# A change to a kernel

A Trainium2 kernel in Tile for eight cores. Each change is traced through the code before it is run; then its result is given, and at the end why.

## The inputs

From the reference program:

~~~python
kernel_name = 'mk_conv_seq_d1_conv_nhwc256_f00ea6'
~~~

The reference program's inputs, by name, type and shape, before any split over the cores:

~~~text
x: bfloat16 [16, 64, 64, 256]
L0_conv_qkv_w: bfloat16 [256, 768]
L0_conv_qkv_b: bfloat16 [768]
L0_conv_proj_w: bfloat16 [256, 256]
L0_conv_proj_b: bfloat16 [256]
L0_conv_n1_w: bfloat16 [256]
L0_conv_n1_b: bfloat16 [256]
L0_conv_n2_w: bfloat16 [256]
L0_conv_n2_b: bfloat16 [256]
L0_conv_mlp_w1: bfloat16 [256, 512]
L0_conv_mlp_b1: bfloat16 [512]
L0_conv_mlp_w2: bfloat16 [512, 256]
L0_conv_mlp_b2: bfloat16 [256]
~~~

## The kernel

This version passes the check below.

~~~python
import numpy as np
import concourse.bass as bass
import concourse.tile as tile
from concourse import mybir
from concourse.libnrt import ArmIdentity
from concourse.kernels.custom_comms.operand import get_peer_info
BF = mybir.dt.bfloat16
F32 = mybir.dt.float32
U16 = mybir.dt.uint16
ACT = mybir.ActivationFunctionType
ALU = mybir.AluOpType
POOL = mybir.EngineType.Pool
SP = mybir.EngineType.SP
NARM = 512
Q0 = [0, 9, 18, 27, 36, 45, 54]
QN = [9, 9, 9, 9, 9, 9, 10]
K0 = [0, 8, 17, 26, 35, 44, 53]
GROUPS = [[0, 1, 2, 3], [4, 5, 6]]
STYPE = [0, 1, 1, 1, 1, 1, 2]
SCALE = 32 ** -0.5
BIG = -30000.0
def input_shard_spec():
    return {"x": (("core_a", "core_b", "hbm"), None, None, None)}
def _rel(s, i):
    return min(max(i - 1, 0), 61) - K0[s]
def _mask_tables():
    left = np.zeros((128, 128), np.float32)
    for r in range(9):
        for a in range(11):
            for b in range(11):
                if not (r <= a <= r + 2):
                    left[r, a * 11 + b] = BIG
                if not (r <= b <= r + 2):
                    left[9 + r, a * 11 + b] = BIG
    offs = {}
    cols = []
    o = 0
    for ty, s in ((0, 0), (1, 1), (2, 6)):
        for gi, g in enumerate(GROUPS):
            offs[(ty, gi)] = o
            for blk in g:
                for i in range(Q0[s], Q0[s] + QN[s]):
                    for j in range(Q0[blk], Q0[blk] + QN[blk]):
                        v = np.zeros(32, np.float32)
                        v[_rel(s, i)] = 1.0
                        v[9 + _rel(blk, j)] = 1.0
                        cols.append(v)
                        o += 1
    right = np.stack(cols, axis=1)
    l4 = np.zeros((128, 128), np.float32)
    r4 = np.zeros((128, o), np.float32)
    for g in range(4):
        l4[32 * g:32 * g + 32] = left[:32]
        r4[32 * g:32 * g + 32] = right
    return l4, r4, offs, o
def kernel(tc, ins, outs):
    nc = tc.nc
    I = {k.replace("L0_conv_", ""): v for k, v in ins.items()}
    x2d = I["x"].rearrange("b h w c -> (b h w) c")
    out2d = outs[0].rearrange("b h w c -> (b h w) c")
    l4, r4, moffs, mtot = _mask_tables()
    l4_d = nc.inline_tensor(l4, name="mask_left")
    r4_d = nc.inline_tensor(r4, name="mask_right")
    eye_d = nc.inline_tensor(np.eye(128, dtype=np.float32), name="eye128")
    log2pa = {}
    for k in range(NARM):
        a = ArmIdentity(k, n=NARM)
        log2pa[(a.node_id_4, a.logical)] = a.pa
    from contextlib import ExitStack
    es = ExitStack()
    with es:
        sb = lambda name, bufs: es.enter_context(tc.sbuf_pool(name=name, bufs=bufs))
        es.enter_context(tc.manual_schedule(engines={mybir.EngineType.Activation, mybir.EngineType.PE}))
        cp = sb("const", 1)
        xp = sb("xp", 16)
        hp = sb("hp", 3)
        h2p = sb("h2p", 4)
        qkp = sb("qkp", 2)
        wp_ = sb("wp_", 2)
        vp = sb("vp", 2)
        pp = sb("pp", 2)
        rp = sb("rp", 2)
        tp = sb("tp", 2)
        gp = sb("gp", 4)
        op = sb("op", 2)
        sp = sb("sp", 2)
        psS = es.enter_context(tc.psum_pool(name="psS", bufs=1))
        psO = es.enter_context(tc.psum_pool(name="psO", bufs=1))
        psW = es.enter_context(tc.psum_pool(name="psW", bufs=2))
        S = psS.tile([128, 4, 512], F32, name="S", tag="S")
        xT = [[xp.tile([128, 2, 512], BF, name=f"xT{i}_{j}", tag="xT") for j in range(8)] for i in range(2)]
        def load(img):
            for j in range(8):
                nc.sync.dma_start_transpose(xT[img][j][:], x2d[img * 4096 + j * 512: img * 4096 + (j + 1) * 512, :])
        def const(shape, dt, name):
            return cp.tile(shape, dt, name=name)
        wqkv_raw = gp.tile([128, 2, 768], BF, name="wqkv_raw", tag="G")
        w1_raw = gp.tile([128, 2, 512], BF, name="w1_raw", tag="G")
        wqkv = const([128, 2, 768], BF, "wqkv")
        wp = const([128, 2, 256], BF, "wp")
        w1 = const([128, 2, 512], BF, "w1")
        w2 = const([128, 4, 256], BF, "w2")
        vecs = const([128, 18], BF, "vecs")
        vecf = const([128, 18], F32, "vecf")
        b1c = const([128, 4], BF, "b1c")
        b2b = const([128, 2, 256], BF, "b2b")
        ident = const([128, 128], BF, "ident")
        ml = const([128, 128], BF, "ml")
        mr = const([128, mtot], BF, "mr")
        ones = const([128, 32], BF, "ones")
        qkb = const([128, 2], F32, "qkb")
        pbe = const([128, 2], F32, "pbe")
        b1e = const([128, 4], F32, "b1e")
        vbb = const([128, 2], BF, "vbb")
        SET = "natural_log_exp_and_others"
        def load(img, js):
            for j in js:
                nc.sync.dma_start_transpose(xT[img][j][:], x2d[img * 4096 + j * 512: img * 4096 + (j + 1) * 512, :])
        load(0, range(2))
        nc.scalar.preload_act_table_set(SET)
        with nc.allow_non_contiguous_dma("small vectors"):
            vec = lambda nm, c, n: nc.gpsimd.dma_start(vecs[:, c:c + n], I[nm].rearrange("(m p) -> p m", p=128))
            nc.sync.dma_start(wqkv_raw[:], I["qkv_w"].rearrange("(k p) m -> p k m", p=128))
            vec("n1_w", 0, 2)
            vec("n1_b", 2, 2)
            vec("qkv_b", 8, 6)
            load(0, range(2, 4))
            nc.gpsimd.dma_start(ml[:], l4_d[:])
            nc.gpsimd.dma_start(mr[:], r4_d[:])
            load(0, range(4, 8))
            vec("n2_w", 4, 2)
            vec("n2_b", 6, 2)
            vec("proj_b", 14, 2)
            nc.gpsimd.dma_start(ident[:], eye_d[:])
            nc.sync.dma_start(wp[:], I["proj_w"].rearrange("(k p) m -> p k m", p=128))
            nc.sync.dma_start(w1_raw[:], I["mlp_w1"].rearrange("(k p) m -> p k m", p=128))
            nc.sync.dma_start(w2[:], I["mlp_w2"].rearrange("(k p) m -> p k m", p=128))
            nc.sync.dma_start(b1c[:], I["mlp_b1"].rearrange("(m p) -> p m", p=128))
            for t in range(2):
                nc.sync.dma_start(b2b[:, t, :], I["mlp_b2"][:].partition_broadcast(128))
        load(1, range(8))
        nc.vector.memset(ones[:], 1.0)
        def fold0():
            nc.vector.tensor_copy(vecf[:, 0:4], vecs[:, 0:4])
            nc.vector.tensor_copy(vecf[:, 8:14], vecs[:, 8:14])
            for k in range(2):
                nc.vector.tensor_scalar(wqkv[:, k, :], wqkv_raw[:, k, :], vecf[:, k:k + 1], None, op0=ALU.mult)
        def fold_bias(dst, w, m, src, add):
            pb = psW.tile([128, 512], F32, name="pw", tag="w")
            for k in range(2):
                nc.tensor.matmul(pb[:, 0:1], w[:, k, m * 128:(m + 1) * 128], src[k], start=(k == 0), stop=(k == 1))
            nc.vector.tensor_tensor(dst, pb[:, 0:1], add, op=ALU.add)
        def fold1():
            n1b = [vecs[:, 2 + k:3 + k] for k in range(2)]
            for m in range(2):
                fold_bias(qkb[:, m:m + 1], wqkv_raw, m, n1b, vecf[:, 8 + m:9 + m])
            for m in range(2):
                fold_bias(vbb[:, m:m + 1], wqkv_raw, 4 + m, n1b, vecf[:, 12 + m:13 + m])
        def fold2():
            nc.vector.tensor_copy(vecf[:, 4:8], vecs[:, 4:8])
            nc.vector.tensor_copy(vecf[:, 14:16], vecs[:, 14:16])
            for k in range(2):
                nc.vector.tensor_scalar(w1[:, k, :], w1_raw[:, k, :], vecf[:, 4 + k:5 + k], None, op0=ALU.mult)
            for m in range(2):
                fold_bias(pbe[:, m:m + 1], wp, m, [vbb[:, k:k + 1] for k in range(2)], vecf[:, 14 + m:15 + m])
            for m in range(4):
                fold_bias(b1e[:, m:m + 1], w1_raw, m, [vecs[:, 6 + k:7 + k] for k in range(2)], b1c[:, m:m + 1])
        class Asinh:
            def __init__(self, dst, src, before=None, eng=None):
                self.dst, self.src, self.before = dst, src, before
                self.eng = eng or nc.gpsimd
            def prep(self):
                if self.before:
                    self.before()
                self.u = tp.tile([128, 2, 512], F32, name="u", tag="u")
                self.eng.tensor_tensor(self.u[:], self.src[:], self.src[:], op=ALU.mult)
            def p1(self):
                u, x = self.u, self.src
                nc.scalar.activation(u[:], u[:], ACT.Ln, bias=1.0)
                nc.scalar.activation(u[:], u[:], ACT.Exp, scale=0.5)
                sg = tp.tile([128, 2, 512], BF, name="sg", tag="sg")
                nc.vector.tensor_scalar(sg[:].bitcast(U16), x[:].bitcast(U16), 0x7FFF, None, op0=ALU.bitwise_and)
                nc.vector.tensor_tensor(u[:], sg[:], u[:], op=ALU.add)
            def p2(self):
                u, x = self.u, self.src
                sg = tp.tile([128, 2, 512], BF, name="sg", tag="sg")
                d = self.dst
                L = tp.tile([128, 2, 512], BF, name="L", tag="L")
                nc.scalar.activation(L[:], u[:], ACT.Ln)
                nc.vector.tensor_scalar(sg[:].bitcast(U16), x[:].bitcast(U16), 0x8000, 0x3F80, op0=ALU.bitwise_and, op1=ALU.bitwise_or)
                v = lambda t: t[:].rearrange("p k (r c) -> p k r c", c=64)
                self.eng.tensor_tensor(d, v(L), v(sg), op=ALU.mult)
        big = lambda nm: hp.tile([128, 64, 2, 64], BF, name=nm, tag="h")
        h1 = [None, None]
        A = [None, None]
        H2 = {}
        G = {}
        def a1(img, j, eng=None):
            return Asinh(h1[img][:, 8 * j:8 * j + 8].rearrange("p r k c -> p k r c"), xT[img][j], eng=eng)
        def proj(img, j):
            for m in range(2):
                ps = psW.tile([128, 512], F32, name="pw", tag="w")
                for hh in range(2):
                    nc.tensor.matmul(ps[:].rearrange("p (r c) -> p r c", c=64), wp[:, hh, m * 128:(m + 1) * 128],
                                     A[img][:, 8 * j:8 * j + 8, hh, :], start=(hh == 0), stop=(hh == 1))
                xt = xT[img][j]
                nc.vector.scalar_tensor_tensor(xt[:, m, :], ps[:], pbe[:, m:m + 1], xt[:, m, :], op0=ALU.add, op1=ALU.add)
        def a2(img, j):
            H2[img, j] = h = h2p.tile([128, 2, 512], BF, name=f"h2_{img}_{j}", tag="h2")
            return Asinh(h[:].rearrange("p k (r c) -> p k r c", c=64), xT[img][j], before=lambda: proj(img, j))
        def qkv(img, s):
            hv = h1[img]
            Kt = qkp.tile([128, 2, 7, 121], BF, name="Kt", tag="K")
            Qt = qkp.tile([128, 2, 640], BF, name="Qt", tag="Q")
            Vt = vp.tile([128, 7, 256], BF, name="Vt", tag="V")
            Wt = wp_.tile([128, 2, 7, 121], BF, name="Wt", tag="W")
            work = []
            def window(b):
                nc.gpsimd.tensor_copy(Wt[:, :, b, :].rearrange("p k (r c) -> p k r c", c=11),
                                      hv[:, K0[s]:K0[s] + 11, :, K0[b]:K0[b] + 11].rearrange("p r k c -> p k r c"))
            def kproj(hh, b0, nb):
                ps = psW.tile([128, 512], F32, name="pw", tag="w")
                for k in range(2):
                    nc.tensor.matmul(ps[:, :nb * 121], wqkv[:, k, (2 + hh) * 128:(3 + hh) * 128],
                                     Wt[:, k, b0:b0 + nb, :].rearrange("p b t -> p (b t)"), start=(k == 0), stop=(k == 1))
                nc.vector.tensor_copy(Kt[:, hh, b0:b0 + nb, :].rearrange("p b t -> p (b t)"), ps[:, :nb * 121])
            def qproj(hh, r0, nr):
                ps = psW.tile([128, 512], F32, name="pw", tag="w")
                for k in range(2):
                    nc.tensor.matmul(ps[:, :nr * 64].rearrange("p (r c) -> p r c", c=64), wqkv[:, k, hh * 128:(hh + 1) * 128],
                                     hv[:, Q0[s] + r0:Q0[s] + r0 + nr, k, :], start=(k == 0), stop=(k == 1))
                nc.vector.tensor_scalar(Qt[:, hh, r0 * 64:(r0 + nr) * 64], ps[:, :nr * 64], qkb[:, hh:hh + 1], None, op0=ALU.add)
            def vproj(b0, nb):
                ps = psW.tile([128, 512], F32, name="pw", tag="w")
                for b in range(nb):
                    for k in range(2):
                        nc.tensor.matmul(ps[:121, b * 256:(b + 1) * 256], Wt[:, k, b0 + b, :], wqkv[:, k, 512:768], start=(k == 0), stop=(k == 1))
                nc.vector.tensor_copy(Vt[:121, b0:b0 + nb, :], ps[:121, :nb * 256].rearrange("p (b c) -> p b c", b=nb))
            def w4():
                for b in range(7):
                    window(b)
            n2 = QN[s] - 5
            work = [w4,
                    lambda: (qproj(0, 0, 5), qproj(0, 5, n2)),
                    lambda: (qproj(1, 0, 5), qproj(1, 5, n2)),
                    lambda: (kproj(0, 0, 4), kproj(0, 4, 3)),
                    lambda: (vproj(0, 2), vproj(2, 2)),
                    lambda: (vproj(4, 2), vproj(6, 1)),
                    lambda: (kproj(1, 0, 4), kproj(1, 4, 3))]
            return (Qt, Kt, Vt), work
        class HG:
            def __init__(self, img, s, gi, hh, QKV):
                self.img, self.s, self.gi, self.hh = img, s, gi, hh
                self.Qt, self.Kt, self.Vt = QKV
                self.grp = GROUPS[gi]
                self.nr = QN[s]
                self.offs = {}
                o = 0
                for b in self.grp:
                    self.offs[b] = o
                    o += self.nr * QN[b]
                self.n = o
            def scores(self):
                n, nr, hh, offs = self.n, self.nr, self.hh, self.offs
                mo = moffs[(STYPE[self.s], self.gi)]
                Qv = self.Qt[:].rearrange("p h (r c) -> p h r c", c=64)
                for g in range(4):
                    nc.tensor.matmul(S[:121, g, :n], ml[32 * g:32 * g + 18, :121], mr[32 * g:32 * g + 18, mo:mo + n],
                                     start=True, stop=False, tile_position=(32 * g, 0))
                for b in self.grp:
                    w = QN[b]
                    for g in range(4):
                        nc.tensor.matmul(S[:121, g, offs[b]:offs[b] + nr * w],
                                         self.Kt[32 * g:32 * g + 32, hh, b, :],
                                         Qv[32 * g:32 * g + 32, hh, 0:nr, Q0[b]:Q0[b] + w],
                                         start=False, stop=(b == self.grp[-1]), tile_position=(32 * g, 0))
            def exp(self):
                n = self.n
                self.P = P = pp.tile([128, 4, 360], BF, name="P", tag="P")
                nc.scalar.activation(P[:121, :, :n], S[:121, :, :n], ACT.Exp, scale=SCALE)
            def pv(self):
                n, nr, hh, offs, P = self.n, self.nr, self.hh, self.offs, self.P
                self.O = O = psO.tile([128, 512], F32, name="O", tag="O")
                self.D = D = psO.tile([128, 512], F32, name="D", tag="D")
                for g in range(4):
                    nc.tensor.matmul(D[32 * g:32 * g + 32, :n], ones[:121, :32], P[:121, g, :n],
                                     start=True, stop=True, tile_position=(0, 32 * g))
                for b in self.grp:
                    w = QN[b]
                    for g in range(4):
                        nc.tensor.matmul(O[32 * g:32 * g + 32, offs[b]:offs[b] + nr * w],
                                         self.Vt[:121, b, hh * 128 + 32 * g:hh * 128 + 32 * g + 32],
                                         P[:121, g, offs[b]:offs[b] + nr * w],
                                         start=True, stop=True, tile_position=(0, 32 * g))
            def norm(self):
                n, nr, hh, s, O = self.n, self.nr, self.hh, self.s, self.O
                r = rp.tile([128, 360], F32, name="r", tag="r")
                nc.scalar.activation(r[:, :n], self.D[:, :n], ACT.Ln)
                nc.scalar.activation(r[:, :n], r[:, :n], ACT.Exp, scale=-1.0)
                rows = A[self.img][:, Q0[s]:Q0[s] + nr, hh]
                runs = [(0, 4)] if self.gi == 0 else [(4, 2), (6, 1)]
                for b0, nb in runs:
                    w, lo = QN[b0], self.offs[b0]
                    hi = lo + nb * nr * w
                    src = lambda t: t[:, lo:hi].rearrange("p (b r c) -> p b r c", b=nb, c=w)
                    nc.vector.tensor_tensor(rows[:, :, Q0[b0]:Q0[b0] + nb * w].rearrange("p r (b c) -> p b r c", c=w),
                                            src(O), src(r), op=ALU.mult)
        def mlp1(img, j):
            g = gp.tile([128, 4, 512], BF, name="G", tag="G")
            h2 = H2[img, j]
            for m in range(4):
                for k in range(2):
                    nc.tensor.matmul(S[:, m, :], w1[:, k, m * 128:(m + 1) * 128], h2[:, k, :], start=(k == 0), stop=(k == 1))
                nc.scalar.activation(g[:, m, :], S[:, m, :], ACT.Gelu, bias=b1e[:, m:m + 1])
            G[img, j] = g
        def gelu_batch(img, js):
            nc.scalar.preload_act_table_set("gelu_and_others")
            for j in js:
                mlp1(img, j)
            nc.scalar.preload_act_table_set(SET)
        def mlp2(img, j, i):
            g, xt = G[img, j], xT[img][j]
            ps = psW.tile([128, 512], F32, name="pw", tag="w")
            for t in range(2):
                for k in range(4):
                    nc.tensor.matmul(ps[:, t * 256:(t + 1) * 256], g[:, k, i * 256 + t:i * 256 + 256:2], w2[:, k, :], start=(k == 0), stop=False)
                for c in range(2):
                    nc.tensor.matmul(ps[:, t * 256 + c * 128:t * 256 + (c + 1) * 128],
                                     xt[:, c, i * 256 + t:i * 256 + 256:2], ident[:], start=False, stop=(c == 1))
            ot = op.tile([128, 512], BF, name="ot", tag="ot")
            nc.vector.tensor_tensor(ot[:], ps[:], b2b[:].rearrange("p t c -> p (t c)"), op=ALU.add)
            send(img, j * 512 + i * 256, ot)
        def send(img, tok, ot):
            st = sp.tile([128, 7, 512], BF, name="st", tag="st")
            dst = lambda q: out2d[(q * 2 + img) * 4096 + tok:(q * 2 + img) * 4096 + tok + 256, :].rearrange("(p t) c -> p (t c)", t=2)
            with tc.collective(replica_groups=[list(range(8))], shared_outs=[st[:]], sems=1, alternate_barrier_sems=True) as cc:
                sem = cc.sems[0]
                for arm in tc.SwitchCoreId([POOL, SP], n=NARM):
                    r = arm.logical % 8
                    base = arm.logical - r
                    root = log2pa[(arm.node_id_4, base)]
                    if r != 0:
                        pi = get_peer_info(arm.pa, root)
                        cc.remote_dma(st[:, r - 1, :], ot[:], remote_sem=sem, pid=pi.peer_pid,
                                      routing_id=pi.peer_routing_id, dma_engine_mask=pi.peer_dma_mask)
                    else:
                        tot = sum(bin(get_peer_info(log2pa[(arm.node_id_4, base + q)], arm.pa).peer_dma_mask).count("1") for q in range(1, 8))
                        cc.wait_entry_barrier(synchronizes=[st[:]])
                        cc.wait_inc(sem, tot, acquire=[st[:]])
                        nc.sync.dma_start(dst(0), ot[:])
                        for q in range(1, 8):
                            nc.sync.dma_start(dst(q), st[:, q - 1, :])
        class Fill:
            def __init__(self, units):
                self.todo = [*units]
                self.half = False
                self.ready = False
            def step(self):
                if not self.todo:
                    return
                unit = self.todo[0]
                if not self.half:
                    if not self.ready:
                        unit.prep()
                    unit.p1()
                    self.half = True
                    self.ready = False
                    if len(self.todo) > 1:
                        self.todo[1].prep()
                        self.ready = True
                else:
                    unit.p2()
                    self.half = False
                    self.todo.pop(0)
            def add(self, units):
                first = not self.todo
                self.todo += units
                if self.todo and not self.ready and not (self.half and len(self.todo) < 2):
                    self.todo[1 if self.half else 0].prep()
                    self.ready = True
            def drain(self, n=99):
                while self.todo and n:
                    self.step()
                    n -= 1
        fill = Fill([])
        h1[0] = big("h1_0")
        fill.add([a1(0, 0, nc.vector), a1(0, 1, nc.vector)])
        fill.drain(1)
        fold0()
        fold1()
        fill.drain()
        nxt, work = qkv(0, 0)
        for w in work:
            w()
        fill.add([a1(0, 2, nc.vector)])
        fill.drain()
        A[0] = big("A0")
        h1[1] = big("h1_1")
        units = {g: [] for g in range(14)}
        for c in range(3, 16):
            units[c - 3 if c < 9 else c - 4].append((a1, c // 8, c % 8))
        for c in range(6):
            units[1 + c].append((a2, 0, c))
            units[8 + c].append((a2, 1, c))
        units[7] += [(a2, 0, 6), (a2, 0, 7)]
        gelu_after = {4: (0, range(0, 4)), 7: (0, range(4, 8)), 11: (1, range(0, 4)), 13: (1, range(4, 6))}
        prev = None
        cur = [HG(0, 0, gi, hh, nxt) for hh in range(2) for gi in range(2)]
        cur[0].scores()
        pcs = []
        for g in range(14):
            img, s = divmod(g, 7)
            if g == 1:
                fold2()
            if g == 7:
                A[1] = big("A1")
            if g + 1 < 14:
                nxt, work = qkv(*divmod(g + 1, 7))
                work[0]()
                wq = work[1:]
                after = [HG(*divmod(g + 1, 7), gi, hh, nxt) for hh in range(2) for gi in range(2)]
            else:
                wq, after = [], []
            mine = units[g]
            steps = 2 * len(mine)
            quota = -(-len(pcs) // (min([b for b in gelu_after if b >= g]) - g + 1))
            first = 0 if quota > 3 else 1
            for i in range(4):
                hg = cur[i]
                hg.exp()
                if i < 3:
                    cur[i + 1].scores()
                elif after and g not in gelu_after:
                    after[0].scores()
                if prev:
                    prev.norm()
                if i == 0:
                    fill.add([f(a, b) for f, a, b in mine])
                if wq:
                    wq.pop(0)()
                hg.pv()
                prev = hg
                if wq and i < 2:
                    wq.pop(0)()
                if i >= first and pcs and quota > 0:
                    mlp2(*pcs.pop(0))
                    quota -= 1
                fill.drain((steps * (i + 1)) // 4 - (steps * i) // 4)
            cur = after
            if g in gelu_after:
                if g == 13:
                    prev.norm()
                    fill.add([a2(1, 6)])
                im, js = gelu_after[g]
                gelu_batch(im, js)
                pcs += [(im, j, i) for j in js for i in range(2)]
                if after:
                    after[0].scores()
        fill.add([a2(1, 7)])
        while pcs:
            mlp2(*pcs.pop(0))
        fill.drain()
        gelu_batch(1, range(6, 8))
        for j in (6, 7):
            for i in range(2):
                mlp2(1, j, i)
~~~

## The check

Each version is built for the chip and then run in the instruction-level simulator with its race detector on. The run must end, and the outputs must be finite and agree with the reference within bounds. A version can fail by a data race, a semaphore race, a deadlock, NaN or inf, wrong values, a read of memory that it has not written, or a refusal by the build. The simulator fills memory that was never written with NaN and refuses most reads of bytes that still belong to an earlier tile. Tile gives a tile its slot at its first write; tiles of one tag take their slots in the order in which the code first writes them, while other ready work may be reordered; a deadlock over slots is found when the kernel is built.

## Change 1, to the kernel above

~~~diff
--- before.py
+++ after.py
@@ -81,6 +81,7 @@
         pp = sb("pp", 2)
         rp = sb("rp", 2)
         tp = sb("tp", 2)
+        up = sb("up", 3)
         gp = sb("gp", 4)
         op = sb("op", 2)
         sp = sb("sp", 2)
@@ -172,7 +173,7 @@
             def prep(self):
                 if self.before:
                     self.before()
-                self.u = tp.tile([128, 2, 512], F32, name="u", tag="u")
+                self.u = up.tile([128, 2, 512], F32, name="u", tag="u")
                 self.eng.tensor_tensor(self.u[:], self.src[:], self.src[:], op=ALU.mult)
             def p1(self):
                 u, x = self.u, self.src
@@ -309,15 +310,22 @@
             g = gp.tile([128, 4, 512], BF, name="G", tag="G")
             h2 = H2[img, j]
             for m in range(4):
+                if m == 1:
+                    ps = psO.tile([128, 512], F32, name="O", tag="O")
+                elif m == 3:
+                    ps = psO.tile([128, 512], F32, name="D", tag="D")
+                else:
+                    ps = psW.tile([128, 512], F32, name="pw", tag="w")
                 for k in range(2):
-                    nc.tensor.matmul(S[:, m, :], w1[:, k, m * 128:(m + 1) * 128], h2[:, k, :], start=(k == 0), stop=(k == 1))
-                nc.scalar.activation(g[:, m, :], S[:, m, :], ACT.Gelu, bias=b1e[:, m:m + 1])
+                    nc.tensor.matmul(ps[:], w1[:, k, m * 128:(m + 1) * 128], h2[:, k, :], start=(k == 0), stop=(k == 1))
+                nc.scalar.activation(g[:, m, :], ps[:], ACT.Gelu, bias=b1e[:, m:m + 1])
             G[img, j] = g
         def gelu_batch(img, js):
             nc.scalar.preload_act_table_set("gelu_and_others")
             for j in js:
                 mlp1(img, j)
-            nc.scalar.preload_act_table_set(SET)
+            if max(js) < 7 or img == 0:
+                nc.scalar.preload_act_table_set(SET)
         def mlp2(img, j, i):
             g, xt = G[img, j], xT[img][j]
             ps = psW.tile([128, 512], F32, name="pw", tag="w")
@@ -351,59 +359,65 @@
                         for q in range(1, 8):
                             nc.sync.dma_start(dst(q), st[:, q - 1, :])
         class Fill:
-            def __init__(self, units):
-                self.todo = [*units]
-                self.half = False
-                self.ready = False
+            def __init__(self):
+                self.todo, self.pend, self.prepped, self.g = [], None, 0, -1
+            def add(self, g, make):
+                self.todo.append((g, make))
+            def prep_next(self):
+                if self.prepped == 0 and self.todo and self.todo[0][0] <= self.g:
+                    self.todo[0] = (self.todo[0][0], self.todo[0][1]())
+                    self.todo[0][1].prep()
+                    self.prepped = 1
             def step(self):
-                if not self.todo:
-                    return
-                unit = self.todo[0]
-                if not self.half:
-                    if not self.ready:
-                        unit.prep()
-                    unit.p1()
-                    self.half = True
-                    self.ready = False
-                    if len(self.todo) > 1:
-                        self.todo[1].prep()
-                        self.ready = True
-                else:
-                    unit.p2()
-                    self.half = False
-                    self.todo.pop(0)
-            def add(self, units):
-                first = not self.todo
-                self.todo += units
-                if self.todo and not self.ready and not (self.half and len(self.todo) < 2):
-                    self.todo[1 if self.half else 0].prep()
-                    self.ready = True
-            def drain(self, n=99):
-                while self.todo and n:
-                    self.step()
-                    n -= 1
-        fill = Fill([])
+                self.prep_next()
+                unit = self.todo.pop(0)[1]
+                self.prepped = 0
+                unit.p1()
+                self.prep_next()
+                old, self.pend = self.pend, unit
+                return old.p2 if old else lambda: None
+            def flush(self):
+                if self.pend:
+                    self.pend.p2()
+                self.pend = None
+            def run(self, n):
+                for _ in range(n):
+                    self.step()()
+        fill = Fill()
         h1[0] = big("h1_0")
-        fill.add([a1(0, 0, nc.vector), a1(0, 1, nc.vector)])
-        fill.drain(1)
+        for j in range(3):
+            fill.add(-1, lambda j=j: a1(0, j, nc.vector))
+        fill.run(1)
         fold0()
         fold1()
-        fill.drain()
+        fill.run(1)
+        fill.flush()
         nxt, work = qkv(0, 0)
         for w in work:
             w()
-        fill.add([a1(0, 2, nc.vector)])
-        fill.drain()
+        fill.run(1)
+        fill.flush()
         A[0] = big("A0")
         h1[1] = big("h1_1")
-        units = {g: [] for g in range(14)}
-        for c in range(3, 16):
-            units[c - 3 if c < 9 else c - 4].append((a1, c // 8, c % 8))
-        for c in range(6):
-            units[1 + c].append((a2, 0, c))
-            units[8 + c].append((a2, 1, c))
-        units[7] += [(a2, 0, 6), (a2, 0, 7)]
-        gelu_after = {4: (0, range(0, 4)), 7: (0, range(4, 8)), 11: (1, range(0, 4)), 13: (1, range(4, 6))}
+        count = {g: 0 for g in range(16)}
+        def unit(g, early, f, img, j):
+            fill.add(early, lambda: f(img, j))
+            count[g] += 1
+        for g in range(14):
+            if g < 6:
+                unit(g, g - 1, a1, (g + 3) // 8, (g + 3) % 8)
+            if 5 <= g < 12:
+                unit(g, g - 1, a1, 1, g - 4)
+            if 1 <= g < 7:
+                unit(g, g, a2, 0, g - 1)
+            if g == 7:
+                unit(g, g, a2, 0, 6)
+                unit(g, g, a2, 0, 7)
+            if g >= 8:
+                unit(g, g, a2, 1, g - 8)
+        unit(14, 14, a2, 1, 6)
+        unit(15, 14, a2, 1, 7)
+        gelu_after = {4: (0, range(0, 4)), 8: (0, range(4, 8)), 11: (1, range(0, 4))}
         prev = None
         cur = [HG(0, 0, gi, hh, nxt) for hh in range(2) for gi in range(2)]
         cur[0].scores()
@@ -421,10 +435,14 @@
                 after = [HG(*divmod(g + 1, 7), gi, hh, nxt) for hh in range(2) for gi in range(2)]
             else:
                 wq, after = [], []
-            mine = units[g]
-            steps = 2 * len(mine)
-            quota = -(-len(pcs) // (min([b for b in gelu_after if b >= g]) - g + 1))
+            slots = [[], [], [], []]
+            n = count[g]
+            for i in range(n):
+                slots[4 * i // n].append(0)
+                slots[(4 * i + 2) // n if n < 3 else (4 * i + 2) // n].append(1)
+            quota = -(-len(pcs) // (min([b for b in gelu_after if b >= g], default=13) - g + 1))
             first = 0 if quota > 3 else 1
+            p2 = None
             for i in range(4):
                 hg = cur[i]
                 hg.exp()
@@ -435,31 +453,40 @@
                 if prev:
                     prev.norm()
                 if i == 0:
-                    fill.add([f(a, b) for f, a, b in mine])
+                    fill.g = g
+                    fill.prep_next()
                 if wq:
                     wq.pop(0)()
                 hg.pv()
                 prev = hg
                 if wq and i < 2:
                     wq.pop(0)()
+                for kind in slots[i]:
+                    if kind == 0:
+                        p2 = fill.step()
+                    else:
+                        p2()
                 if i >= first and pcs and quota > 0:
                     mlp2(*pcs.pop(0))
                     quota -= 1
-                fill.drain((steps * (i + 1)) // 4 - (steps * i) // 4)
             cur = after
             if g in gelu_after:
-                if g == 13:
-                    prev.norm()
-                    fill.add([a2(1, 6)])
+                fill.flush()
                 im, js = gelu_after[g]
                 gelu_batch(im, js)
                 pcs += [(im, j, i) for j in js for i in range(2)]
-                if after:
-                    after[0].scores()
-        fill.add([a2(1, 7)])
+                after[0].scores()
+        prev.norm()
+        fill.g = 14
         while pcs:
             mlp2(*pcs.pop(0))
-        fill.drain()
+        fill.run(1)
+        gelu_batch(1, range(4, 6))
+        fill.run(1)
+        fill.flush()
+        for j in (4, 5):
+            for i in range(2):
+                mlp2(1, j, i)
         gelu_batch(1, range(6, 8))
         for j in (6, 7):
             for i in range(2):
~~~

### Trace

1. The diff in order, what each hunk touches.
 - A new pool `up` with 3 buffers. Tag "u" moves from `tp` (2 buffers) to `up`. SBUF only.
 - `mlp1`: the Gelu input moves from the four banks of `S` to four tiles: m=0 `pw` (psW, 2 buffers), m=1 `O` (psO, 1 buffer), m=2 `pw`, m=3 `D` (psO, 1 buffer).
 - `gelu_batch`: the reload of `SET` is left out after the last batch.
 - `Fill` is rewritten: lazily made units, one prep ahead, and p2 held back in `pend`.
 - Start-up: three a1 units driven by `run`/`flush`.
 - Unit lists and `gelu_after`: the batches are now after g=4, 8 and 11; the old g=13 entry goes, and with it the `prev.norm()` inside the `if g in gelu_after` block.
 - Group loop: `slots` decides when p1 and p2 are traced; `fill.flush()` comes before `gelu_batch`.
 - Tail: `prev.norm()`, two more runs, a batch for j=4,5 and one for j=6,7.

2. Space. "u" is [128, 2, 512] F32, 4096 bytes per partition. Three buffers in place of two add 4096 bytes. Large pools: xp 32768, hp 49152, h2p 8192, K 6784, Q 5120, W 6784, V 7168, P 5760, r 2880, sg+L 8192, up 12288, G 16384, ot 2048, st 14336, consts about 13.7 KB. The sum is about 191.5 KB, against the roughly 208 KiB that the Trainium skill's SBUF page leaves usable. It fits. PSUM stays at 4 (S) + 2 (O, D) + 2 (pw) = 8 banks.

3. `Fill` at start-up. `run(1)`: `prep_next` preps a1(0,0) since -1 <= -1; pop, p1, prep of a1(0,1), `pend` = unit 0, and a no-op is returned. Second `run(1)`: p1 of unit 1, prep of unit 2, then p2 of unit 0; `flush` does p2 of unit 1. `qkv(0,0)` reads `h1[0]` rows 0 to 10 in its windows, and units 0 and 1 give rows 0 to 15. Third `run(1)` and `flush` finish unit 2. No lambda is popped unprepped here.

4. `slots` by hand. n=1: p1 in slot 0, p2 in slot 2. n=2: p1 0, p2 1, p1 2, p2 3. n=3: p1 and p2 in 0, p1 in 1, then slot 2 holds p2 of step 1 before p1 of step 2, and p2 in 3. Each returned closure is called before the next `step` replaces it. At g=5 the three units are a1(1,0), a1(1,1), a2(0,4), matching `count[5]` = 3. At g=13 a2(1,6) has early 14 > 13, so it is not prepped until `fill.g = 14`. The Python side closes.

5. Does an early prep read an `A` row before norm writes it? `unit(g, g, a2, ...)` has early = g, and `fill.g = g` is set after `prev.norm()` at i=0. a2(0,0) at g=1 reads rows 0 to 7, and strip 0 wrote rows 0 to 8. a2(0,6) at g=7 reads rows 48 to 55, with strip 6 done. Closed by the placement of `fill.g = g`.

6. H2 with four buffers. At g=4 the four tiles H2[0,0..3] are written by the end of `flush`; H2[0,4] comes at g=5, after the batch. At g=8 `flush` traces p2 of a2(1,0), a fifth H2 tile, before the batch that reads H2[0,4..7]. Its write is on GpSimd, which is not in the manual schedule, and PE's mlp1 does not depend on it, so it can simply wait for the slot. No cycle is shown there.

7. Now the new PSUM tiles of `mlp1`. Who holds `O` and `D` when the first batch is traced? In the group loop each trip does `hg.exp()`, the next scores, `prev.norm()` for the previous group, `hg.pv()`, and `prev = hg`. So at g=4, i=3, `prev.norm()` consumes the O and D of cur[2], then `hg.pv()` of cur[3] writes new `self.O` and `self.D`. The norm of cur[3] is traced only at g=5, i=0: `if prev: prev.norm()`.

8. Between them stands `if g in gelu_after: fill.flush() ... gelu_batch(im, js)`. Is there any norm in that block? The old block had one only under `if g == 13`, now removed; the remaining `prev.norm()` is after the whole loop. None of `fill.flush()`'s work (`p2`) touches O or D. So cur[3]'s tiles are live, with their readers still to come.

9. Trace `mlp1(0, 0)` with that state. m=0: `pw` has two slots and gets one. m=1: `ps = psO.tile(..., tag="O")`, whose first write is the matmul with `start=(k == 0)`. Pool `psO` has `bufs=1`, so the slot must be released by cur[3]'s O. A release depends on every accessor of the tile, which includes the VectorE read `src(O)` in cur[3].norm.

10. Could that norm simply run earlier than it was written? VectorE's part could be reordered, but it multiplies by `r`, which comes from `nc.scalar.activation(r[:, :n], self.D[:, :n], ACT.Ln)` and the Exp after it. Both are on Activation, and `tc.manual_schedule(engines={Activation, PE})` keeps that engine in code order. In code order ahead of that Ln stand all the Gelu activations of the batch, the `SET` preload and `hg.exp()` of g=5.

11. The cycle: the PE matmul of mlp1 m=1 waits for slot O; slot O waits for cur[3].norm's multiply; the multiply waits for ACT Ln/Exp of `r`; these stand on ACT behind `ACT.Gelu` of m=1; that Gelu waits for the m=1 matmul. m=3 closes the same ring through D, directly through the Ln that reads `self.D`. No other buffer is in `psO`, so no schedule breaks it.

12. The old `mlp1` wrote `S`, whose only pending user was cur[3].exp(), already traced; after[0].scores() was kept for after the batch. That is why the deferred norm did no harm with `S`. The same ring recurs at g=8 and g=11. The tail batches come after `prev.norm()` and would be free of it.

13. Remaining places. In the tail the `SET` reload is skipped only when `max(js)` is 7 and img is 1, and no Ln or Exp follows that batch. Operands are legal: matmul into one 2 KiB bank each, ACT reading PSUM, a bf16 write to SBUF. G reuse: the raw weights' last reads are in `fold1` and `fold2` (g=1), before g=4.

14. Weighing. One fault is found, certain on every schedule and met at the first Gelu batch, g=4: a slot cycle over the single O and D buffers between the PE matmul, the deferred norm and the fixed ACT order. It does not become a race or a stale read, since the new tile cannot take the slot before the old one's readers are done. The forecast is a deadlock, found while the kernel is built.

Verdict before the run: it deadlocks (chance of passing: 4 in 100).

### Result

The version deadlocked.

~~~text
concourse.bass_interp.DeadlockException: Deadlock detected!
Tile O_1730 (needed by I-1731, InstMatmult from kernel.py::320) is waiting for a slot of tag 'O' (without tag= or offset=, a tile's tag is its name) of pool 'psO' (bufs=1); all of that tag's slots are held by O_1696.
Tile sg_3137 (needed by I-3140, InstTensorScalarPtr from kernel.py::191) is waiting for a slot of tag 'sg' (without tag= or offset=, a tile's tag is its name) of pool 'tp' (bufs=2); all of that tag's slots are held by sg_1888, sg_1959.
If the tiles on a line above must be live at the same time, raise bufs= for their tag or give some of them another tag.
Core 0, ins I-1732, InstMatmult from kernel.py::320 deadlocked waiting for instruction I-1731, InstMatmult from kernel.py::320 to start in instruction I-1732
Core 0, ins I-1733, InstActivation from kernel.py::321 deadlocked waiting for instruction I-1732, InstMatmult from kernel.py::320 to complete in instruction I-1733
Core 0, ins I-1735, InstMatmult from kernel.py::320 deadlocked waiting for instruction I-1732, InstMatmult from kernel.py::320 to start in instruction I-1735
Core 0, ins I-1737, InstActivation from kernel.py::321 deadlocked waiting for instruction I-1736, InstMatmult from kernel.py::320 to complete in instruction I-1737
Core 0, ins I-1737, InstActivation from kernel.py::321 deadlocked waiting for instruction I-1733, InstActivation from kernel.py::321 to start in instruction I-1737
Core 0, ins I-1741, InstActivation from kernel.py::321 deadlocked waiting for instruction I-1737, InstAc
~~~

## Trying a fix

Steps 7 to 11 found it: O_1696 holds tag 'O' of psO, so O_1730's matmul at I-1731 waits; sg_3137 is likely downstream. A repair must trace the deferred norm before every batch. The same slip of deferral, a1(0, 3)'s p2 held past group 0, needs a flush before qkv(0, 2).

~~~diff
--- before.py
+++ after.py
@@ -426,4 +426,5 @@
             img, s = divmod(g, 7)
             if g == 1:
+                fill.flush()
                 fold2()
             if g == 7:
@@ -473,4 +474,6 @@
             if g in gelu_after:
                 fill.flush()
+                prev.norm()
+                prev = None
                 im, js = gelu_after[g]
                 gelu_batch(im, js)
~~~

Norm's Ln and Exp now precede every Gelu, so O and D drain; None prevents a second norm. The deadlock hid another fault: windows at g=1 read rows 17 to 27 of h1_0, while rows 24 to 31 still awaited p2. The new flush writes them first; later a1 units are completed by a following a2 step. H2, G and u counts fit. An unseen slot or space limit remains the main risk. Chance of passing: 87 in 100.

The patched version passed the check.

The pass confirms the norm and the flush together; neither hunk was tested alone, and the patched version was not run on a chip. The patch cures the fault. It gives up the deferral of the norm past three batches and of a1(0, 3)'s p2 past group 0. "must trace the deferred norm before every batch" is too strong: the tail batches needed nothing, and `pw` for m=1 and m=3 would also break the ring. "later a1 units are completed by a following a2 step" misses a1(1, 0): the step of a1(1, 1) returns its p2, in g=5, still ahead of the windows at g=6 that read its rows.

## Why change 1 failed

Tile releases a slot only after all the accesses to its tile; `tc.manual_schedule` holds Activation and PE in code order. A reader traced behind the work that wants its tile's slot therefore closes a ring when it, or something it waits for, stands on one of these engines behind an instruction that is held up by that work. Before the change the Gelus read `S`, whose last user was already traced.

The second fault follows another rule: Tile takes its dependencies from the order in which the code traces the accesses, so a read traced ahead of the write that should feed it does not wait for that write. Before the change, group 0's own `fill.drain` traced both p1 and p2 of a1(0,3), ahead of the windows for strip 2.

On a chip. The build stops while the instructions are being ordered, so no program exists and nothing reaches a chip.

The trace in hindsight. Steps 7 to 11 decided it, and the message matches the ring through m=1.

Step 4 misses the first trip in "n=1: p1 in slot 0, p2 in slot 2": at g=0 `pend` is None after the earlier `flush`, so `step` returns `lambda: None`, and slot 2 traces no p2. In the failing version the p2 of a1(0,3), rows 24 to 31, is traced in slot 1 of g=1, after that group's `work[0]()` has traced the copy of rows 17 to 27 for strip 2. Rows 24 to 27 are then unwritten. So step 14's "One fault is found" misses a second, which no run showed by itself and which the flush at the top of g=1 removes.

The first result settles the deferred norm at the first batch only; the batches at 8 and 11 were not reached. The patched version reached them and passed with the same pools, so the space sum's conclusion that they fit held.

To carry over. When a change moves work onto a tag whose slots may all be held, under a fixed engine order, check whether a deferred reader of an earlier tile of that tag is traced behind that work. When a held-back step returns its predecessor's work, trace the first trip, where there is none.
